# A change to a kernel

A Trainium2 kernel in Tile for eight cores. Each change is traced through the code before it is run; then its result is given, and at the end why.

## The inputs

From the reference program:

~~~python
kernel_name = 'mk_adaln_d1_jaxref_r8_b23a58'
~~~

The reference program's inputs, by name, type and shape, before any split over the cores:

~~~text
L0_attn_x: bfloat16 [2, 2048, 128]
L0_attn_Wi: bfloat16 [384, 128]
L0_attn_conv_w: bfloat16 [192, 1, 4]
L0_attn_conv_b: bfloat16 [192]
L0_attn_Wg: bfloat16 [384, 192]
L0_attn_bg: bfloat16 [384]
L0_attn_forget_base: bfloat16 [192]
L0_attn_Wo: bfloat16 [128, 192]
L0_ffn_centroids: bfloat16 [8, 128]
L0_ffn_ln_g: bfloat16 [8, 128]
L0_ffn_ln_b: bfloat16 [8, 128]
L0_ffn_w1: bfloat16 [8, 128, 512]
L0_ffn_b1: bfloat16 [8, 512]
L0_ffn_w2: bfloat16 [8, 512, 128]
L0_ffn_b2: bfloat16 [8, 128]
L0_c: bfloat16 [2, 128]
L0_wmod: bfloat16 [128, 768]
~~~

## The kernel

This version passes the check below.

~~~python
import math
import ml_dtypes
import numpy as np
import concourse.bass as bass
import concourse.tile as tile
from concourse import mybir
from concourse.libnrt import ArmIdentity
from concourse.kernels.custom_comms.operand import get_peer_info
F32 = mybir.dt.float32
F16 = mybir.dt.float16
I32 = mybir.dt.int32
BF = mybir.dt.bfloat16
AF = mybir.ActivationFunctionType
OP = mybir.AluOpType
ENG = mybir.EngineType
GROUPS = [list(range(8))]
D = 128
HID = 192
NT = 4
E = 8
FF = 512
EPS = 1e-5
WARM0 = 8
WARM1 = 0
WARM2 = 6
def input_shard_spec():
    return {
        "L0_attn_x": ("core_a", ("core_b", "hbm"), None),
        "L0_c": ("core_a", None),
    }
def _core_table():
    t = np.zeros((8, 128, 20), np.float32)
    for r in range(8):
        t[r, :, 0] = 0.0 if r % 4 == 0 else 1.0
        t[r, :, 1] = 0.0 if r % 4 == 3 else 1.0
        if r > 0:
            t[r, :, 2 + r - 1] = 1.0
            for j in range(3):
                t[r, 3 * (r - 1) + j, 16 + j] = 1.0
    return t.reshape(1024, 20)
def _consts_b():
    t = np.zeros((128, 288), np.float32)
    t[:, 0:128] = np.eye(128)
    t[:, 128:256] = np.triu(np.ones((128, 128)), 1)
    t[:, 256:288] = np.tile(np.arange(8) - 16, 4)[None, :]
    return t.astype(ml_dtypes.bfloat16)
def _consts_16():
    return np.eye(128, dtype=np.float16)
def _consts_f():
    t = np.zeros((128, 298), np.float32)
    t[:, 296] = np.arange(128) * 128 - 2048
    t[:, 297] = t[:, 296] + 127
    t[:, 0:8] = np.arange(8)[None, :] * 128 + np.arange(128)[:, None] - 2048
    t[:, 8:40] = np.tile(np.arange(8, 0, -1), 4)[None, :]
    t[:, 40:168] = np.eye(128)
    t[:, 168:296] = np.eye(128) - 1.0 / 128
    return t
def kernel(tc, ins, outs):
    nc = tc.nc
    x_in = ins["L0_attn_x"]
    Wi, conv_w, conv_b = ins["L0_attn_Wi"], ins["L0_attn_conv_w"], ins["L0_attn_conv_b"]
    Wg, bg, fb, Wo = ins["L0_attn_Wg"], ins["L0_attn_bg"], ins["L0_attn_forget_base"], ins["L0_attn_Wo"]
    cent, ln_g, ln_b = ins["L0_ffn_centroids"], ins["L0_ffn_ln_g"], ins["L0_ffn_ln_b"]
    w1, b1, w2, b2 = ins["L0_ffn_w1"], ins["L0_ffn_b1"], ins["L0_ffn_w2"], ins["L0_ffn_b2"]
    c_in, wmod_in = ins["L0_c"], ins["L0_wmod"]
    out = outs[0]
    core_d = nc.inline_tensor(_core_table(), name="core_c")
    cb_d = nc.inline_tensor(_consts_b(), name="consts_b")
    c16_d = nc.inline_tensor(_consts_16(), name="consts_16")
    iota_d = nc.inline_tensor((np.arange(1024) - 2048).astype(np.float16).reshape(1, 1024), name="iota_c")
    cf_d = nc.inline_tensor(_consts_f(), name="consts_f")
    sb_cm = tc.sbuf_pool(name="sb", bufs=1)
    ps_cm = tc.psum_pool(name="ps", bufs=1)
    with sb_cm as sb, ps_cm as ps, tc.manual_schedule(engines={ENG.PE, ENG.DVE, ENG.Activation, ENG.Pool}):
        V, A, T, G = nc.vector, nc.scalar, nc.tensor, nc.gpsimd
        def S(shape, dt, name):
            return sb.tile(shape, dt, name=name)
        def P(shape, dt, name, tag, bufs):
            return ps.tile(shape, dt, name=name, tag=tag, bufs=bufs)
        xf = x_in[:, :, :].flatten_outer_dims()
        DV = (0, 1, 3, 5, 7)
        x_sb = S([128, NT, D], BF, "x_sb")
        xhs = S([3, D], BF, "xhs")
        xh = S([24, D], BF, "xh")
        core = S([128, 20], F32, "core")
        c_col = S([128, 1], BF, "c_col")
        rf = S([3, 64], BF, "rf")
        rb = S([9, 128], BF, "rb")
        wi = S([128, 4, D], BF, "wi")
        cwb = S([128, HID, 4], BF, "cwb")
        wmod = S([128, 6 * D], BF, "wmod")
        wg = S([128, 3, HID], BF, "wg")
        wo = S([128, HID], BF, "wo")
        cstb = S([128, 288], BF, "cstb")
        id16 = S([128, 128], F16, "id16")
        iota = S([128, 1024], F16, "iota")
        cstf = S([128, 298], F32, "cstf")
        cg = S([24, D], BF, "cg")
        b1r = S([8, FF], BF, "b1r")
        b2r = S([8, D], BF, "b2r")
        w1_sb = S([128, E, FF], BF, "w1_sb")
        w2_sb = S([128, E, 4, D], BF, "w2_sb")
        epsc = S([128, 1], F32, "epsc")
        pre0 = S([128, 1], F32, "pre0")
        V.memset(epsc[:], EPS)
        ecol = S([128, 1], F32, "ecol")
        V.memset(ecol[:], math.e)
        zb = S([128, 512], BF, "zb")
        V.memset(zb[:], 0.0)
        one6 = S([128, 1], F32, "one6")
        V.memset(one6[:], 1.0 + 1e-6)
        st = S([128, NT + 1, 6], F32, "st")
        mv = S([128, NT + 1, 2], F32, "mv")
        pay = S([128, 4], F32, "pay")
        V.memset(pay[:], 0.0)
        onesb = S([128, 128], BF, "onesb")
        V.memset(onesb[:], 1.0)
        wgT_t = S([128, 384], F16, "wgT_t")
        V.memset(wgT_t[:], 0.0)
        z16 = S([128, 128], F16, "z16")
        V.memset(z16[:], 0.0)
        b2g = S([128, D], BF, "b2g")
        b2x = S([8, D], BF, "b2x")
        bz = S([128, 5, 4, 8], BF, "bz")
        allo = [S([128, 7, 2 * D], BF, "allo%d" % i) for i in range(2)]
        V.memset(allo[0][:], 0.0)
        dmy = P([128, 512], F32, "dmy", "y", 1)
        with nc.allow_non_contiguous_dma(reason="small parameter columns"):
            wiv = Wi[:, :].rearrange("(g r) d -> r g d", r=HID)
            wgv = Wg[:, :].rearrange("(g r) d -> r g d", r=HID)
            A.activation(pre0[:], epsc[:], AF.Sqrt)
            nc.sync.dma_start(out=x_sb[:], in_=xf[:, :].rearrange("(p i) d -> p i d", i=NT))
            nc.sync.dma_start(out=xhs[:], in_=xf[509:512, :])
            A.dma_start(out=c_col[:], in_=c_in[0, :].unsqueeze(1))
            A.dma_start(out=wi[:, 0:4:2, :], in_=wiv[0:128])
            A.dma_start(out=wi[0:64, 1:4:2, :], in_=wiv[128:192])
            pid_s = nc.sync.partition_id()
            nc.sync.dma_start(out=core[:], in_=core_d[bass.ds(pid_s * 128, 128), :])
            nc.sync.dma_start(out=wg[:, 0:2, :], in_=wgv[0:128])
            nc.sync.dma_start(out=wg[0:64, 2, :], in_=wgv[128:192, 0])
            nc.sync.dma_start(out=wg[64:128, 2, :], in_=wgv[128:192, 1])
            G.dma_start(out=cstb[:], in_=cb_d[:, :])
            G.dma_start(out=wmod[:, 0:384], in_=wmod_in[:, 0:384])
            G.dma_start(out=cwb[:].rearrange("p h k -> p (h k)"), in_=conv_w[:, :, :].rearrange("h o k -> o (h k)").broadcast_to((128, HID * 4)))
            with tc.collective(replica_groups=GROUPS, shared_outs=[xh[:]], sems=1, stream="halo") as cc:
                (recv,) = cc.sems
                inc = cc.remote_dma_broadcast_einops(xh[:], xhs[:], remote_sem=recv, repeat="R p f -> S (R p) f")
                cc.wait_inc(recv, inc, acquire=[xh[:]])
            nsc = S([128, 1], F32, "nsc")
            ex = S([128, 1], F32, "ex")
            V.bn_stats(out=st[:, 0, :], in_=x_sb[:, 0, :])
            V.bn_stats(out=st[:, 1, :], in_=x_sb[:, 1, :])
            V.tensor_scalar(nsc[:], c_col[:], -1.0, 80.0, op0=OP.mult, op1=OP.min)
            V.bn_stats(out=st[:, 2, :], in_=x_sb[:, 2, :])
            V.bn_stats(out=st[:, 3, :], in_=x_sb[:, 3, :])
            for i in range(NT):
                V.bn_aggr(out=mv[:, i, :], in_=st[:, i, :])
            G.tensor_tensor(ex[:], ecol[:], nsc[:], OP.pow)
            A.copy(allo[1][:], zb[:, 0:256].unsqueeze(1).broadcast_to((128, 7, 256)))
            nc.sync.dma_start(out=rb[0:3].rearrange("a (r b) -> a r b", r=2), in_=conv_b[:].rearrange("(a b) -> a b", b=64).unsqueeze(1).broadcast_to((3, 2, 64)))
            nc.sync.dma_start(out=rb[3:9].rearrange("a (r b) -> a r b", r=2), in_=bg[:].rearrange("(a b) -> a b", b=64).unsqueeze(1).broadcast_to((6, 2, 64)))
            nc.sync.dma_start(out=rf[:], in_=fb[:].rearrange("(a b) -> a b", b=64))
            nc.sync.dma_start(out=cstf[:], in_=cf_d[:, :])
            nc.sync.dma_start(out=wmod[:, 384:768], in_=wmod_in[:, 384:768])
            nc.sync.dma_start(out=wo[:], in_=Wo[:, :])
            nc.sync.dma_start(out=cg[0:8], in_=cent[:, :])
            nc.sync.dma_start(out=cg[8:16], in_=ln_g[:, :])
            nc.sync.dma_start(out=cg[16:24], in_=ln_b[:, :])
            w1v = w1[:, :, :].rearrange("e d f -> d e f")
            nc.sync.dma_start(out=w1_sb[:, 0:4, :], in_=w1v[:, 0:4, :])
            nc.sync.dma_start(out=w1_sb[:, 4:8, :], in_=w1v[:, 4:8, :])
            nc.sync.dma_start(out=id16[:], in_=c16_d[:, :])
            nc.sync.dma_start(out=b1r[:], in_=b1[:, :])
            nc.sync.dma_start(out=b2r[:], in_=b2[:, :])
            nc.sync.dma_start(out=w2_sb[:], in_=w2[:, :, :].rearrange("e (f c) d -> f e c d", c=4))
            nc.sync.dma_start(out=iota[:], in_=iota_d[:, :].broadcast_to((128, 1024)))
        identb = cstb[:, 0:128]
        utri = cstb[:, 128:256]
        ebase = cstb[:, 256:288]
        ident = cstf[:, 40:168]
        cmat = cstf[:, 168:296]
        def warm(n, src=None):
            for _ in range(n):
                if src is None:
                    T.matmul(dmy[:], zb[:, 0:128], zb[:], start=True, stop=True)
                else:
                    T.matmul(dmy[:], z16[:], src, start=True, stop=True)
        def tr(dst, src, k):
            T.transpose(dst, src, identb[0:k, 0:k])
        warm(WARM0)
        sg = S([128, 1], F32, "sg")
        shl = S([128, 2], BF, "shl")
        wiP = P([128, 4, 128], BF, "wiP", "t", 2)
        for a in (2, 0):
            tr(wiP[:, a, :], wi[:, a, :], 128)
        for a in (3, 1):
            for q in range(2):
                tr(wiP[:, a, q * 64:q * 64 + 64], wi[0:64, a, :], 64)
        sd1 = S([128, NT + 1], F32, "sd1")
        A.activation(sd1[:, 0:NT], mv[:, 0:NT, 1], AF.Sqrt, bias=epsc[:])
        wiT = S([128, 4 * 128], F16, "wiT")
        A.copy(wiT[:], wiP[:].rearrange("p a b -> p (a b)"))
        modp = P([128, 6, 2], F32, "modp", "t", 2)
        uTm = S([128, 4, 128], F16, "uTm")
        uTt = S([128, 4, 128], F16, "uTt")
        def tap_m(eng, k):
            eng.tensor_tensor(uTm[:, k, :], wiT[:, 256:384], cwb[:, 0:128, k], OP.mult)
        tap_m(G, 0)
        for k in (3, 2, 1, 0):
            G.tensor_tensor(uTt[:, k, :].rearrange("p (a b) -> p a b", a=2), wiT[:, 384:512].rearrange("p (a b) -> p a b", a=2),
                            cwb[:, 128:192, k].unsqueeze(1).broadcast_to((128, 2, 64)), OP.mult)
        G.memset(b2g[:], 0.0)
        G.memset(bz[:], 0.0)
        modc = S([128, 6], F32, "modc")
        r1 = S([128, NT + 1], F32, "r1")
        V.reciprocal(r1[:, 0:NT], sd1[:, 0:NT])
        ca1 = S([128, 1], F32, "ca1")
        xn = S([128, NT, D], BF, "xn")
        xnh = S([24, D], F32, "xnh")
        hT = S([128, 3 + 512], F16, "hT")
        xq = [P([128, 256], BF, "xp%d" % j, "m", 4) for j in range(2)]
        xp = [q[:].rearrange("p (a b) -> p a b", b=128) for q in xq]
        colp = P([128, 24], F32, "colp", "z", 1)
        xph = colp[:, 12:15]
        gp = P([128, 384], BF, "gp", "m", 4)
        gp2 = P([64, 384], BF, "gp2", "m", 4)
        small = [lambda: V.reciprocal(sg[:], sg[:]),
                 lambda: V.tensor_tensor(shl[:, 0:1], sg[:], c_col[:], OP.mult),
                 lambda: V.scalar_tensor_tensor(shl[:, 1:2], c_col[:], sg[:], shl[:, 0:1], op0=OP.mult, op1=OP.subtract),
                 lambda: V.bn_stats(out=st[0:24, NT, :], in_=xh[:])]
        V.tensor_scalar(sg[:], ex[:], 1.0, None, op0=OP.add)
        for i in range(NT):
            V.tensor_scalar(xn[:, i, :], x_sb[:, i, :], mv[:, i, 0:1], r1[:, i:i + 1], op0=OP.subtract, op1=OP.mult)
            tr(xq[i // 2][:, (i % 2) * 128:(i % 2) * 128 + 128], xn[:, i, :], 128)
            small[i]()
            if i == 2:
                for j in range(3):
                    T.matmul(modp[:, j, :], wmod[:, j * D:(j + 1) * D], shl[:], start=True, stop=True)
        V.tensor_reduce(out=modc[:, 0:3], in_=modp[:, 0:3], axis=mybir.AxisListType.X, op=OP.add)
        V.bn_aggr(out=mv[0:24, NT, :], in_=st[0:24, NT, :])
        V.tensor_scalar(ca1[:], modc[:, 1:2], 1.0, None, op0=OP.add)
        for a in range(3):
            tr(gp[:, a * 128:(a + 1) * 128], wg[:, a, 0:128], 128)
            tr(gp2[:, a * 128:(a + 1) * 128], wg[:, a, 128:192], 128)
        warm(WARM1)
        tap_m(V, 3)
        hTv = hT[:, 3:515].rearrange("d (p i) -> d i p", i=NT)
        A.activation(hTv[:, 0:2, :], xp[0], AF.Identity, scale=ca1[:], bias=modc[:, 0:1])
        V.tensor_scalar(hTv[:, 2:4, :], xp[1], ca1[:], modc[:, 0:1], op0=OP.mult, op1=OP.add)
        tap_m(V, 2)
        A.activation(sd1[0:24, NT:NT + 1], mv[0:24, NT, 1:2], AF.Sqrt, bias=epsc[0:24])
        tap_m(V, 1)
        wgT_m = S([128, 384], F16, "wgT_m")
        A.copy(wgT_t[0:64], gp2[:])
        ra = S([3, 2, 64], F32, "ra")
        A.activation(ra[:], rf[:].unsqueeze(1).broadcast_to((3, 2, 64)), AF.Softplus)
        A.activation(pre0[:], epsc[:], AF.Tanh)
        colv = S([128, 8], F32, "colv")
        cp3 = colp[:, 0:12].rearrange("p (a b) -> p a b", b=3)
        cv2 = colv[:].rearrange("p (a b) -> p a b", b=2)
        T.matmul(colp[:, 3:12], rb[:], identb[0:9, 0:9], start=True, stop=True)
        V.reciprocal(r1[0:24, NT:NT + 1], sd1[0:24, NT:NT + 1])
        V.tensor_copy(cv2[0:64, 1:4, :], cp3[0:64, 1:4, 0:3:2])
        V.tensor_copy(cv2[64:128, 1:4, :], cp3[64:128, 1:4, 1:3])
        V.tensor_copy(colv[64:128, 5:6], colp[64:128, 11:12])
        ca0 = S([128, 2], F32, "ca0")
        G.tensor_tensor(ca0[:, 0:1], ca1[:], core[:, 0:1], OP.mult)
        G.tensor_tensor(ca0[:, 1:2], modc[:, 0:1], core[:, 0:1], OP.mult)
        V.tensor_scalar(xnh[:], xh[:], mv[0:24, NT, 0:1], r1[0:24, NT:NT + 1], op0=OP.subtract, op1=OP.mult)
        def clampsign(dst, src, shape, nm):
            p = S(shape, F32, nm + "_p")
            n = S(shape, F32, nm + "_n")
            G.tensor_scalar(p[:], src, 0.25, -0.25, op0=OP.max, op1=OP.add)
            G.tensor_scalar(n[:], src, -0.25, None, op0=OP.min)
            G.tensor_scalar(dst, src, 0.0, 0.5, op0=OP.is_ge, op1=OP.mult)
            G.tensor_tensor(p[:], p[:], n[:], OP.add)
            G.tensor_tensor(dst, dst, p[:], OP.add)
        gah = S([128, 1], F32, "gah")
        clampsign(gah[:], modc[:, 2:3], [128, 1], "ga")
        G.tensor_scalar(gah[:], gah[:], 0.5, None, op0=OP.mult)
        wos16 = S([128, 256], F16, "wos16")
        G.tensor_scalar(wos16[:, 0:HID], wo[:], gah[:], None, op0=OP.mult)
        G.tensor_copy(wos16[:, HID:256], wos16[:, 128:HID])
        uP_m = P([128, 512], F32, "uP_m", "m", 4)
        uP_t = P([128, 512], F32, "uP_t", "m", 4)
        gP_m = P([128, 512], F32, "gP_m", "m", 4)
        gP_t = P([128, 512], F32, "gP_t", "m", 4)
        def conv(up_, w, ks=(3, 2, 1, 0)):
            for k in ks:
                T.matmul(up_[:, 3 - k:512], w[:, k, :], hT[:, 3:3 + 512 - (3 - k)], start=(k == 3), stop=(k == 0))
        def conv_halo(up_, w):
            for k in (0, 1, 2):
                T.matmul(up_[:, 0:3 - k], w[:, k, :], hT[:, k:3], start=(k == 0), stop=(k == 2))
        u_m = S([128, 512], F16, "u_m")
        u_t = S([128, 512], F16, "u_t")
        rows = S([128, 3, D], F32, "rows")
        sb_bc = rows[:, 0, :]
        hb = S([128, 3], F32, "hb")
        V.tensor_copy(wgT_m[:], gp[:])
        conv(uP_m, uTm)
        conv(uP_t, uTt, (3, 2))
        T.matmul(xph, xnh[:], core[0:24, 16:19], start=True, stop=True)
        conv(uP_t, uTt, (1, 0))
        V.tensor_scalar(u_m[:], uP_m[:], colv[:, 2:3], None, op0=OP.add)
        V.tensor_scalar(hT[:, 0:3], xph, ca0[:, 0:1], ca0[:, 1:2], op0=OP.mult, op1=OP.add)
        conv_halo(colp[:, 16:19], uTm)
        conv_halo(colp[:, 20:23], uTt)
        V.tensor_scalar(u_t[:], uP_t[:], colv[:, 3:4], None, op0=OP.add)
        V.tensor_scalar(hb[:], colv[:, 4:7], 0.5, None, op0=OP.mult)
        V.tensor_tensor(u_m[:, 0:3], colp[:, 16:19], u_m[:, 0:3], OP.add)
        V.tensor_tensor(u_t[:, 0:3], colp[:, 20:23], u_t[:, 0:3], OP.add)
        modq = dmy[:, 0:6].rearrange("p (a b) -> p a b", b=2)
        for j in range(3, 6):
            T.matmul(modq[:, j - 3, :], wmod[:, j * D:(j + 1) * D], shl[:], start=True, stop=True)
        rowp = P([128, 3, D], F32, "rowp", "t", 2)
        for k in range(2):
            T.matmul(rowp[:].rearrange("p a d -> p (a d)"), shl[:, k:k + 1].broadcast_to((128, 128)), wmod[:, 3 * D:6 * D],
                     start=(k == 0), stop=(k == 1))
        V.tensor_copy(rows[:], rowp[:])
        V.tensor_reduce(out=modc[:, 3:6], in_=modq, axis=mybir.AxisListType.X, op=OP.add)
        fP = [P([128, 512], F32, "fP0", "m", 4), P([128, 512], F32, "fP1", "m", 4), P([128, 512], F32, "fP2", "z", 1)]
        T.matmul(fP[0][:], wgT_m[:, 0:128], u_m[:], start=True, stop=False)
        T.matmul(fP[0][:], wgT_t[:, 0:128], u_t[:], start=False, stop=True)
        T.transpose(colp[:, 0:3], ra[:].rearrange("a b c -> a (b c)"), ident[0:3, 0:3])
        cgp = P([128, 24], BF, "cgp", "t", 2)
        tr(cgp[:], cg[:], 24)
        V.tensor_copy(cv2[0:64, 0:1, :], cp3[0:64, 0:1, 0:3:2])
        V.tensor_copy(cv2[64:128, 0:1, :], cp3[64:128, 0:1, 1:3])
        m4 = S([128, 2], F32, "m4")
        V.tensor_scalar(m4[:], colv[:, 0:2], -4.0, None, op0=OP.mult)
        cgT = S([128, 24], F32, "cgT")
        V.tensor_copy(cgT[:], cgp[:])
        T.matmul(fP[1][:], wgT_m[:, 256:384], u_m[:], start=True, stop=False)
        T.matmul(fP[1][:], wgT_t[:, 256:384], u_t[:], start=False, stop=True)
        T.matmul(fP[2][:], wgT_m[:, 128:256], u_m[:], start=True, stop=False)
        T.matmul(fP[2][:], wgT_t[:, 128:256], u_t[:], start=False, stop=True)
        T.matmul(gP_m[:], wiT[:, 0:128], hT[:, 3:515], start=True, stop=True)
        T.matmul(gP_t[:], wiT[:, 128:256], hT[:, 3:515], start=True, stop=True)
        T0 = S([128, 512], F32, "T0")
        T1 = S([128, 512], F32, "T1")
        T2 = S([128, 512], F16, "T2")
        al_m = S([128, 512], F32, "al_m")
        al_t = S([64, 512], F32, "al_t")
        sT = S([128, 2], F32, "sT")
        A.activation(T0[:], fP[0][:], AF.Tanh, scale=0.5, bias=hb[:, 0:1], accum_out=sT[:, 0:1])
        A.activation(al_m[:], T0[:], AF.Exp, scale=m4[:, 0:1], bias=m4[:, 0:1])
        A.activation(T1[:], fP[1][:], AF.Tanh, scale=0.5, bias=hb[:, 1:2], accum_out=sT[:, 1:2])
        A.activation(al_t[:], T1[0:64, :], AF.Exp, scale=m4[0:64, 1:2], bias=m4[0:64, 1:2])
        a2_m = S([128, 512], F32, "a2_m")
        a2_t = S([64, 512], F32, "a2_t")
        pl = S([128, 2], F32, "pl")
        aT = S([128, 2], F32, "aT")
        gb_bc = S([128, D], F32, "gb_bc")
        clampsign(gb_bc[:], rows[:, 2, :], [128, D], "gb")
        G.tensor_tensor(a2_m[:], al_m[:], al_m[:], OP.mult)
        G.tensor_tensor(a2_t[:], al_t[:], al_t[:], OP.mult)
        lnbT = S([128, 8], BF, "lnbT")
        V.tensor_copy(lnbT[:], cgT[:, 16:24])
        b1x = dmy[:, 0:32].rearrange("p (c e) -> p c e", e=8)
        for c in range(4):
            T.matmul(b1x[:, c, :], b1r[:, c::4], identb[0:8, 0:8], start=True, stop=False)
            for e in range(E):
                T.matmul(b1x[:, c, e:e + 1], w1_sb[:, e, c::4], lnbT[:, e:e + 1], start=False, stop=(e == E - 1))
        sst = S([128, 6], F32, "sst")
        smv = S([128, 2], F32, "smv")
        V.bn_stats(out=sst[:], in_=sb_bc)
        V.bn_aggr(out=smv[:], in_=sst[:])
        vse = S([128, 1], F32, "vse")
        V.tensor_scalar(vse[:], smv[:, 1:2], EPS, None, op0=OP.add)
        rm = S([128, 138], F32, "rm")
        rw = S([128, 10], F32, "rw")
        wcol = S([128, 1], F32, "wcol")
        G.tensor_scalar(wcol[:], modc[:, 4:5], 1.0, None, op0=OP.add)
        G.tensor_scalar(rw[:, 0:8], cgT[:, 0:8], wcol[:], None, op0=OP.mult)
        G.tensor_scalar(rw[:, 8:9], modc[:, 3:4], smv[:, 0:1], wcol[:], op0=OP.subtract, op1=OP.mult)
        G.tensor_scalar(rw[:, 8:9], rw[:, 8:9], 2.0 / D, None, op0=OP.mult)
        G.tensor_scalar(rw[:, 9:10], wcol[:], 1.0 / D, None, op0=OP.mult)
        xt_t = S([64, 512], F16, "xt_t")
        w1s = S([128, E, FF], BF, "w1s")
        def scale_w1(es):
            for e in es:
                V.tensor_scalar(w1s[:, e, :], w1_sb[:, e, :], cgT[:, 8 + e:9 + e], None, op0=OP.mult)
        scale_w1(range(0, 4))
        Ah_m = S([128, 2, 512], F16, "Ah_m")
        Ac_m, hl_m = Ah_m[:, 0, :], Ah_m[:, 1, :]
        hA_t = S([128, 512], F16, "hA_t")
        iu_m = S([128, 512], F16, "iu_m")
        iu_t = S([64, 512], F16, "iu_t")
        V.scalar_tensor_tensor(pl[:], sT[:], 512.0, m4[:], op0=OP.add, op1=OP.mult)
        A.activation(aT[:], pl[:], AF.Exp)
        A.activation(T2[:], fP[2][:], AF.Tanh, scale=0.5, bias=hb[:, 2:3])
        V.tensor_tensor_scan(Ac_m, al_m[:], zb[:], 1.0, OP.mult, OP.add)
        V.scalar_tensor_tensor(iu_t[:], T1[64:128, :], 1.0, u_t[64:128, :], op0=OP.add, op1=OP.mult)
        V.scalar_tensor_tensor(iu_m[:], T2[:], 1.0, u_m[:], op0=OP.add, op1=OP.mult)
        b1s = S([128, 4, 8], F32, "b1s")
        b1sb = S([128, E, 4], BF, "b1sb")
        nb1 = S([128, E, 4], F32, "nb1")
        V.tensor_copy(b1s[:], b1x)
        V.tensor_copy(b1sb[:].rearrange("p e c -> p c e"), b1s[:])
        V.tensor_scalar(nb1[:], b1sb[:], -1.0, None, op0=OP.mult)
        V.tensor_scalar(pay[:, 0:1], aT[:, 0:1], core[:, 1:2], None, op0=OP.mult)
        V.tensor_scalar(pay[64:128, 2:3], aT[0:64, 1:2], core[64:128, 1:2], None, op0=OP.mult)
        woT = S([128, 256], F16, "woT")
        rmps = S([128, 18], F32, "rmps")
        be_m = S([128, 512], F16, "be_m")
        be_t = S([64, 512], F16, "be_t")
        A.activation(be_m[:], a2_m[:], AF.Sqrt, scale=-1.0, bias=one6[:])
        A.activation(be_t[:], a2_t[:], AF.Sqrt, scale=-1.0, bias=one6[0:64])
        G.tensor_tensor(xt_t[:], iu_t[:], be_t[:], OP.mult)
        xt_m = S([128, 512], F16, "xt_m")
        G.tensor_scalar(rm[:, 0:128], rows[:, 1, :], 1.0, None, op0=OP.add)
        G.tensor_tensor(rm[:, 0:128], rm[:, 0:128], cmat, OP.mult)
        G.tensor_tensor(b2g[0:8], b2r[:], gb_bc[0:8], OP.mult)
        for e in (0, 1, 3, 5, 7, 2, 4, 6):
            G.tensor_tensor(w2_sb[:, e], w2_sb[:, e], gb_bc[:].unsqueeze(1).broadcast_to((128, 4, D)), OP.mult)
        V.tensor_tensor(xt_m[:], iu_m[:], be_m[:], OP.mult)
        V.tensor_tensor_scan(hl_m, al_m[:], xt_m[:], 0.0, OP.mult, OP.add)
        V.tensor_tensor_scan(hA_t[0:64, :], al_t[:], xt_t[:], 0.0, OP.mult, OP.add)
        g_m = S([128, 512], F16, "g_m")
        g_t = S([128, 512], F16, "g_t")
        A.activation(g_m[:], gP_m[:], AF.Gelu)
        A.activation(g_t[:], gP_t[:], AF.Gelu)
        rmp = P([128, 18], F32, "rmp", "t", 2)
        T.matmul(rmp[:, 0:10], cmat, rw[:], start=True, stop=True)
        T.matmul(rmp[:, 10:18], modc[:, 3:4].broadcast_to((128, 128)), cgT[:, 0:8], start=True, stop=True)
        wop = P([128, 256], F16, "wop", "t", 2)
        T.transpose(wop[:, 0:128], wos16[:, 0:128], id16[:])
        T.transpose(wop[:, 128:256], wos16[:, 128:256], id16[:])
        A.copy(woT[:], wop[:])
        A.copy(rmps[:], rmp[:])
        A.copy(rm[:, 128:138], rmps[:, 0:10])
        A.activation(pre0[:], epsc[:], AF.Sqrt)
        warm(4, hl_m)
        V.tensor_scalar(pay[:, 1:2], hl_m[:, 511:512], core[:, 1:2], None, op0=OP.mult)
        V.tensor_scalar(pay[64:128, 3:4], hA_t[0:64, 511:512], core[64:128, 1:2], None, op0=OP.mult)
        rec = S([128, 8, 4], F32, "rec")
        with tc.collective(replica_groups=GROUPS, shared_outs=[rec[:]], sems=1, stream="carry") as cc:
            (recv,) = cc.sems
            inc = cc.remote_dma_broadcast_einops(rec[:], pay[:], remote_sem=recv, repeat="R p f -> S p R f")
            cc.wait_inc(recv, inc, acquire=[rec[:]])
        gh_m = S([128, 512], F16, "gh_m")
        gA_m = S([128, 512], F16, "gA_m")
        ght = S([128, 512], F16, "ght")
        V.tensor_tensor(gh_m[:], g_m[:], hl_m, OP.mult)
        V.tensor_tensor_scan(hA_t[64:128, :], al_t[:], zb[0:64, :], 1.0, OP.mult, OP.add)
        V.tensor_tensor(gA_m[:], g_m[:], Ac_m, OP.mult)
        V.tensor_tensor(ght[:], g_t[:], hA_t[:], OP.mult)
        for e in range(4, 6):
            A.activation(w1s[:, e, :], w1_sb[:, e, :], AF.Copy, scale=cgT[:, 8 + e:9 + e])
        def tk(t, i):
            return t[:].rearrange("c (p i) -> c p i", i=NT)[:, :, i]
        zT = P([128, NT, 128], F32, "zT", "m", 4)
        def perm(t):
            return t[:].rearrange("c (p i) -> c i p", i=NT)
        zP = [P([128, 2, D], F32, "zP0", "z", 1), P([128, 2, D], F32, "zP1", "m", 4)]
        for j in range(2):
            T.matmul(zP[j][:], identb, x_sb[:, 2 * j:2 * j + 2, :], start=True, stop=False)
            for q in range(2):
                T.matmul(zP[j][:, q, :], tk(gh_m, 2 * j + q), woT[:, 0:128], start=False, stop=False)
        T.matmul(zT[:], woT[:, 0:128], perm(gh_m), start=True, stop=False)
        for i in range(NT):
            T.matmul(zT[:, i, :], x_sb[:, i, :], identb, start=False, stop=False)
        pre = S([128, 2, 8], F32, "pre")
        for j in range(2):
            V.tensor_tensor_scan(pre[:, j], rec[:, :, 2 * j], rec[:, :, 2 * j + 1], 0.0, OP.mult, OP.add)
        hin = S([128, 2], F32, "hin")
        hj = S([128, 2, 8], F32, "hj")
        for j in range(2):
            V.scalar_tensor_tensor(hj[:, j], pre[:, j], 1.0, core[:, 2:10], op0=OP.mult, op1=OP.mult, accum_out=hin[:, j:j + 1])
        woh = S([128, D], F16, "woh")
        V.tensor_scalar(woh[:], woT[:, 0:128], hin[:, 0:1], None, op0=OP.mult)
        V.tensor_scalar(woT[64:128, 128:256], woT[64:128, 128:256], hin[64:128, 1:2], None, op0=OP.mult)
        for k, e in enumerate(DV):
            V.tensor_copy(bz[:, k, :, e], b1sb[:, e, :])
        scale_w1(range(6, 8))
        T.matmul(zT[:], woh[:], perm(gA_m), start=False, stop=False)
        T.matmul(zT[:], woT[:, 128:256], perm(ght), start=False, stop=True)
        for j in range(2):
            for q in range(2):
                T.matmul(zP[j][:, q, :], tk(gA_m, 2 * j + q), woh[:], start=False, stop=False)
            for q in range(2):
                T.matmul(zP[j][:, q, :], tk(ght, 2 * j + q), woT[:, 128:256], start=False, stop=(q == 1))
        zTs = S([128, NT, 128], F32, "zTs")
        A.copy(zTs[:, 0:2, :], zT[:, 0:2, :])
        A.copy(zTs[:, 2:4, :], zT[:, 2:4, :])
        def z(i):
            return zP[i // 2][:, i % 2, :]
        x1 = S([128, NT, D], F32, "x1")
        st2 = S([128, NT, 6], F32, "st2")
        mv2 = S([128, NT, 2], F32, "mv2")
        sd2 = S([128, NT], F32, "sd2")
        r2 = S([128, NT], F32, "r2")
        aP = [P([128, 2, 138], F32, "aP%d" % j, "m", 4) for j in range(2)]
        for i in range(NT):
            T.matmul(aP[i // 2][:, i % 2, :], zTs[:, i, :], rm[:], start=True, stop=True)
        bxp = P([8, D], F32, "bxp", "t", 2)
        for k, e in enumerate(DV):
            for c in range(4):
                T.matmul(bxp[:], bz[:, k, c, :], w2_sb[:, e, c, :], start=(k == 0 and c == 0), stop=(k == 4 and c == 3))
        for i in range(NT):
            V.bn_stats(out=st2[:, i, :], in_=z(i))
            if i:
                V.bn_aggr(out=mv2[:, i - 1, :], in_=st2[:, i - 1, :])
        cm = S([128, NT, 10], F32, "cm")
        V.bn_aggr(out=mv2[:, 3, :], in_=st2[:, 3, :])
        V.tensor_copy(cm[:, 0:2, :], aP[0][:, :, 128:138])
        A.activation(sd2[:], mv2[:, :, 1], AF.Sqrt, bias=epsc[:])
        ea2 = S([128, NT], F32, "ea2")
        sqj = S([128, 128], F32, "sqj")
        for i in range(2):
            A.activation(sqj[:], aP[i // 2][:, i % 2, 0:D], AF.Square, scale=float(D) ** -0.5, accum_out=ea2[:, i:i + 1])
        V.reciprocal(r2[:], sd2[:])
        V.tensor_copy(cm[:, 2:4, :], aP[1][:, :, 128:138])
        for i in range(2, 4):
            A.activation(sqj[:], aP[i // 2][:, i % 2, 0:D], AF.Square, scale=float(D) ** -0.5, accum_out=ea2[:, i:i + 1])
        ma2 = S([128, NT], F32, "ma2")
        aff = S([128, NT, E], F32, "aff")
        mu3 = S([128, NT], F32, "mu3")
        mx = S([128, NT], F32, "mx")
        h2 = S([128, NT, D], F32, "h2")
        ohb = S([128, NT, E], BF, "ohb")
        xn3 = S([128, NT, D], BF, "xn3")
        r3 = S([128, NT], F32, "r3")
        t3 = S([128, NT], F32, "t3")
        slm = S([128, NT, E], F32, "slm")
        slot = S([128, NT], F32, "slot")
        sd3 = S([128, NT], F32, "sd3")
        nmr = S([128, NT], F32, "nmr")
        cnts = S([128, E], F32, "cnts")
        slot16 = S([128, NT], F16, "slot16")
        def mod2(i):
            V.scalar_tensor_tensor(h2[:, i, :], aP[i // 2][:, i % 2, 0:D], r2[:, i:i + 1], sb_bc, op0=OP.mult, op1=OP.add)
        V.tensor_tensor(aff[:], cm[:, :, 0:8], r2[:].unsqueeze(2).broadcast_to((128, NT, E)), OP.mult)
        V.tensor_tensor(ma2[:], cm[:, :, 9], cm[:, :, 9], OP.mult)
        V.tensor_tensor(mu3[:], cm[:, :, 9], r2[:], OP.mult)
        V.tensor_tensor(aff[:], aff[:], rmps[:, 10:18].unsqueeze(1).broadcast_to((128, NT, E)), OP.add)
        V.tensor_scalar(mu3[:], mu3[:], smv[:, 0:1], None, op0=OP.add)
        for j in range(2):
            A.copy(x1[:, 2 * j:2 * j + 2, :], zP[j][:])
        V.tensor_reduce(out=mx[:], in_=aff[:], axis=mybir.AxisListType.X, op=OP.max)
        V.tensor_tensor(t3[:], ea2[:], ma2[:], OP.subtract)
        V.tensor_tensor(ohb[:], aff[:], mx[:].unsqueeze(2).broadcast_to((128, NT, E)), OP.is_ge)
        ohf = ohb[:].rearrange("p i e -> p (i e)")
        slp = P([128, 40], F32, "slp", "y", 1)
        T.matmul(slp[:, 0:32], onesb[:], ebase, start=True, stop=False)
        T.matmul(slp[:, 0:32], utri, ohf, start=False, stop=False)
        T.matmul(slp[:, 8:32], onesb[:], ohf[:, 0:24], start=False, stop=False)
        T.matmul(slp[:, 16:32], onesb[:], ohf[:, 0:16], start=False, stop=False)
        T.matmul(slp[:, 24:32], onesb[:], ohf[:, 0:8], start=False, stop=True)
        for i in range(NT):
            T.matmul(slp[:, 32:40], onesb[:], ohb[:, i, :], start=(i == 0), stop=(i == NT - 1))
        dm2 = P([128, 512], F32, "dm2", "t", 2)
        for _ in range(4):
            T.matmul(dm2[:], zb[:, 0:128], zb[:], start=True, stop=True)
        V.tensor_tensor(t3[:], t3[:], r2[:], OP.mult)
        mod2(0)
        V.tensor_tensor(t3[:], t3[:], cm[:, :, 8], OP.add)
        V.tensor_tensor(t3[:], t3[:], r2[:], OP.mult)
        A.activation(sd3[:], t3[:], AF.Sqrt, bias=vse[:])
        mod2(1)
        V.tensor_tensor(slm[:], slp[:, 0:32].rearrange("p (i e) -> p i e", i=NT), ohb[:], OP.mult)
        V.reciprocal(r3[:], sd3[:])
        V.tensor_reduce(out=slot[:], in_=slm[:], axis=mybir.AxisListType.X, op=OP.min)
        V.tensor_copy(cnts[:], slp[:, 32:40])
        V.scalar_tensor_tensor(nmr[:], mu3[:], -1.0, r3[:], op0=OP.mult, op1=OP.mult)
        V.tensor_copy(slot16[:], slot[:])
        gh2 = S([128, NT, D], F32, "gh2")
        res = S([128, NT, D], F32, "res")
        alp = S([128, NT], F32, "alp")
        ea = S([128, NT], F32, "ea")
        cnt = S([128, 1], I32, "cnt")
        xs = S([128, 1024], BF, "xs")
        xsP = [P([128, 512], F32, "xsP", "t", 2) for h in range(2)]
        srP = P([128, 512], F32, "srP", "z", 1)
        for i in range(NT):
            T.matmul(srP[:, i * 128:(i + 1) * 128], slot16[:, i:i + 1].broadcast_to((128, 128)), id16[:],
                     start=True, stop=True)
        for h in range(2):
            for i in range(NT):
                pm = sb.tile([128, 512], BF, name="pm", bufs=8)
                (G if h == 1 and i == NT - 1 else V).tensor_scalar(pm[:], iota[:, h * 512:(h + 1) * 512], slot[:, i:i + 1], None, op0=OP.is_equal)
                if h == 0 and i < 2:
                    mod2(2 + i)
                if h == 0 and i == 3:
                    V.tensor_tensor(b2x[:], bxp[:], b2g[0:8], OP.add)
                if h == 0:
                    A.activation(xn3[:, i, :], h2[:, i, :], AF.Identity, scale=r3[:, i:i + 1], bias=nmr[:, i:i + 1])
                T.matmul(xsP[h][:], xn3[:, i, :], pm[:], start=(i == 0), stop=(i == NT - 1))
            if h == 0:
                A.copy(xs[:, 0:512], xsP[0][:])
        sr = S([128, 512], F16, "sr")
        G.tensor_tensor(gh2[:], h2[:], gb_bc[:].unsqueeze(1).broadcast_to((128, NT, D)), OP.mult)
        G.tensor_tensor(res[:], gh2[:], x1[:], OP.add)
        V.tensor_copy(sr[:], srP[:])
        A.activation(ea[:], mx[:], AF.Tanh, scale=0.5)
        A.copy(xs[:, 512:1024], xsP[1][:])
        ohd8 = S([8, 512], F16, "ohd8")
        ohT = S([8, 512], BF, "ohT")
        pts = [S([128, 512], BF, "pt%d" % e) for e in range(E)]
        ys = S([128, E, D], BF, "ys")
        hps, hcs, ysP = {}, {}, {}
        def up(e):
            hps[e] = P([128, 4, 128], F32, "hp", "m", 4)
            for c in range(4):
                T.matmul(hps[e][:, c, :], w1s[:, e, c::4], xs[:, e * 128:(e + 1) * 128], start=True, stop=True)
        def relu(e):
            hcs[e] = sb.tile([128, 4, 128], BF, name="hc", bufs=8)
            if e in DV:
                V.tensor_tensor(hcs[e][:], hps[e][:], nb1[:, e, :].unsqueeze(2).broadcast_to((128, 4, 128)), OP.max)
            else:
                for c in range(4):
                    A.activation(hcs[e][:, c, :], hps[e][:, c, :], AF.Relu, bias=b1s[:, c, e:e + 1])
        def down(e):
            k = e // 2
            if e % 2 == 0:
                ysP[k] = P([128, 2, D], F32, "ysP", "t", 2)
            for c in range(4):
                T.matmul(ysP[k][:, e % 2, :], hcs[e][:, c, :], w2_sb[:, e, c, :], start=(c == 0), stop=(c == 3))
            if e % 2:
                (V.tensor_copy if k == 2 else A.copy)(ys[:, 2 * k:2 * k + 2, :], ysP[k][:])
        def pt(e):
            V.tensor_scalar(pts[e][:], sr[:], cstf[:, e:e + 1], None, op0=OP.is_equal)
        oP = [P([128, 2, D], F32, "oP0", "z", 1), P([128, 2, D], F32, "oP1", "y", 1)]
        def back(i, es, last):
            for e in es:
                T.matmul(oP[i // 2][:, i % 2, :], pts[e][:, i * 128:(i + 1) * 128], ys[:, e, :], start=False,
                         stop=(last and e == es[-1] and i % 2 == 1))
        for e in (7, 6, 5):
            G.tensor_scalar(pts[e][:], sr[:], cstf[:, e:e + 1], None, op0=OP.is_equal)
        V.tensor_scalar(ohd8[:], sr[0:8], cstf[0:8, 296:297], cstf[0:8, 297:298], op0=OP.max, op1=OP.min)
        up(0)
        relu(0)
        up(1)
        relu(1)
        up(2)
        relu(2)
        up(3)
        V.tensor_tensor(ohT[:], ohd8[:], sr[0:8], OP.is_equal)
        relu(3)
        down(0)
        up(4)
        relu(4)
        pt(0)
        pt(1)
        down(1)
        up(5)
        pt(2)
        pt(3)
        relu(5)
        down(2)
        up(6)
        down(3)
        relu(6)
        up(7)
        relu(7)
        for i in range(NT):
            T.matmul(oP[i // 2][:, i % 2, :], ohT[:, i * 128:(i + 1) * 128], b2x[:], start=(i % 2 == 0), stop=False)
        down(4)
        for i in range(NT):
            back(i, (0, 1, 2, 3), False)
        pt(4)
        V.tensor_scalar(alp[:], ea[:], 0.5, 0.5, op0=OP.mult, op1=OP.add)
        V.tensor_reduce(out=cnt[:], in_=cnts[:], axis=mybir.AxisListType.X, op=OP.max)
        down(5)
        down(6)
        down(7)
        for i in range(NT):
            back(i, (4, 5), False)
        for i in range(NT):
            back(i, (6, 7), True)
        cmax = nc.values_load(cnt[0:1, 0:1], min_val=0, max_val=512)
        with tc.If(cmax > 128):
            x3p = P([128, NT, 128], BF, "x3p", "t", 2)
            for i in range(NT):
                tr(x3p[:, i, :], xn3[:, i, :], 128)
            x3T = S([128, NT * 128], BF, "x3T")
            nc.vector.tensor_copy(x3T[:], x3p[:].rearrange("d i p -> d (i p)"))
            ohd = S([128, NT, E], F32, "ohd")
            V.tensor_tensor(ohd[:], ohb[:], cstf[:, 8:40].rearrange("p (i e) -> p i e", i=NT), OP.mult)
            m2 = S([128, NT], F32, "m2")
            V.tensor_reduce(out=m2[:], in_=ohd[:], axis=mybir.AxisListType.X, op=OP.max)
            ohb32 = S([128, NT, E], F32, "ohb32")
            V.tensor_tensor(ohb32[:], ohd[:], m2[:].unsqueeze(2).broadcast_to((128, NT, E)), OP.is_equal)
            acc = S([128, NT, D], F32, "acc")
            nc.vector.memset(acc[:], 0.0)
            for e in range(E):
                hcs = []
                for c in range(4):
                    hp = P([128, 512], F32, "hpd", "m", 4)
                    nc.tensor.matmul(hp[:], w1s[:, e, c::4], x3T[:], start=True, stop=True)
                    hc = sb.tile([128, 512], BF, name="hcd", bufs=4)
                    nc.vector.tensor_scalar(hc[:], hp[:], b1s[:, c, e:e + 1], 0.0, op0=OP.add, op1=OP.max)
                    hcs.append(hc)
                op_ = P([128, NT, D], F32, "op_", "t", 2)
                for i in range(NT):
                    for c in range(4):
                        nc.tensor.matmul(op_[:, i, :], hcs[c][:, i * 128:(i + 1) * 128], w2_sb[:, e, c, :],
                                         start=(c == 0), stop=False)
                    nc.tensor.matmul(op_[:, i, :], identb[:, e:e + 1].broadcast_to((128, 128)), b2g[:], start=False, stop=True)
                for i in range(NT):
                    nc.vector.scalar_tensor_tensor(acc[:, i, :], op_[:, i, :], ohb32[:, i, e:e + 1], acc[:, i, :],
                                                   op0=OP.mult, op1=OP.add)
            for j in range(2):
                V.tensor_copy(oP[j][:], acc[:, 2 * j:2 * j + 2, :])
        fins = [S([128, 2, D], BF, "fin%d" % i) for i in range(2)]
        for i in range(NT):
            V.scalar_tensor_tensor(fins[i // 2][:, i % 2, :], oP[i // 2][:, i % 2, :], alp[:, i:i + 1], res[:, i, :], op0=OP.mult, op1=OP.add)
        place = {}
        for k in range(128):
            a = ArmIdentity(k, n=128)
            place[a.logical] = a.pa
        pieces = [(j, h) for j in range(2) for h in range(2)]
        with tc.collective(replica_groups=GROUPS, shared_outs=[a[:] for a in allo], sems=4, stream="gather") as cc:
            recvs = cc.sems
            for arm in tc.SwitchCoreId([ENG.Pool], n=128):
                r = arm.logical % 8
                base = arm.logical - r
                if r == 0:
                    cc.wait_entry_barrier(synchronizes=[a[:] for a in allo])
                    total = 0
                    for q in range(1, 8):
                        total += bin(get_peer_info(place[base + q], arm.pa).peer_dma_mask).count("1")
                    for n, (j, h) in enumerate(pieces):
                        cc.wait_inc(recvs[n], total, acquire=[allo[j][h * 64:h * 64 + 64]])
                else:
                    pi = get_peer_info(arm.pa, place[base])
                    for n, (j, h) in enumerate(pieces):
                        cc.remote_dma(allo[j][h * 64:h * 64 + 64, r - 1, :], fins[j][h * 64:h * 64 + 64].rearrange("p i d -> p (i d)"),
                                      remote_sem=recvs[n], pid=pi.peer_pid, routing_id=pi.peer_routing_id,
                                      dma_engine_mask=pi.peer_dma_mask)
        ov = out[:, :, :].flatten_outer_dims().rearrange("(r p i) d -> p r i d", p=128, i=NT)
        for j in range(2):
            A.dma_start(out=ov[:, 0, 2 * j:2 * j + 2, :], in_=fins[j][:])
        for j, h in pieces:
            nc.sync.dma_start(out=ov[h * 64:h * 64 + 64, 1:8, 2 * j:2 * j + 2, :],
                              in_=allo[j][h * 64:h * 64 + 64].rearrange("p r (i d) -> p r i d", d=D))
~~~

## The check

Each version is built for the chip and then run in the instruction-level simulator with its race detector on. The run must end, and the outputs must be finite and agree with the reference within bounds. A version can fail by a data race, a semaphore race, a deadlock, NaN or inf, wrong values, a read of memory that it has not written, or a refusal by the build. The simulator fills memory that was never written with NaN and refuses most reads of bytes that still belong to an earlier tile. Tile gives a tile its slot at its first write; tiles of one tag take their slots in the order in which the code first writes them, while other ready work may be reordered; a deadlock over slots is found when the kernel is built.

## Change 1, to the kernel above

~~~diff
--- before.py
+++ after.py
@@ -216,7 +216,8 @@
         V.reciprocal(r1[:, 0:NT], sd1[:, 0:NT])
         ca1 = S([128, 1], F32, "ca1")
         xn = S([128, NT, D], BF, "xn")
-        xnh = S([24, D], F32, "xnh")
+        xnh = S([24, D], F16, "xnh")
+        sel = S([24, 3], F16, "sel")
         hT = S([128, 3 + 512], F16, "hT")
         xq = [P([128, 256], BF, "xp%d" % j, "m", 4) for j in range(2)]
         xp = [q[:].rearrange("p (a b) -> p a b", b=128) for q in xq]
@@ -264,6 +265,7 @@
         V.tensor_copy(cv2[64:128, 1:4, :], cp3[64:128, 1:4, 1:3])
         V.tensor_copy(colv[64:128, 5:6], colp[64:128, 11:12])
         ca0 = S([128, 2], F32, "ca0")
+        G.tensor_copy(sel[:], core[0:24, 16:19])
         G.tensor_tensor(ca0[:, 0:1], ca1[:], core[:, 0:1], OP.mult)
         G.tensor_tensor(ca0[:, 1:2], modc[:, 0:1], core[:, 0:1], OP.mult)
         V.tensor_scalar(xnh[:], xh[:], mv[0:24, NT, 0:1], r1[0:24, NT:NT + 1], op0=OP.subtract, op1=OP.mult)
@@ -299,16 +301,25 @@
         V.tensor_copy(wgT_m[:], gp[:])
         conv(uP_m, uTm)
         conv(uP_t, uTt, (3, 2))
-        T.matmul(xph, xnh[:], core[0:24, 16:19], start=True, stop=True)
+        T.matmul(xph, xnh[:], sel[:], start=True, stop=True)
         conv(uP_t, uTt, (1, 0))
         V.tensor_scalar(u_m[:], uP_m[:], colv[:, 2:3], None, op0=OP.add)
         V.tensor_scalar(hT[:, 0:3], xph, ca0[:, 0:1], ca0[:, 1:2], op0=OP.mult, op1=OP.add)
         conv_halo(colp[:, 16:19], uTm)
-        conv_halo(colp[:, 20:23], uTt)
+        conv_halo(colp[:, 19:22], uTt)
         V.tensor_scalar(u_t[:], uP_t[:], colv[:, 3:4], None, op0=OP.add)
+        hcor = S([128, 6], F16, "hcor")
+        V.tensor_copy(hcor[:], colp[:, 16:22])
         V.tensor_scalar(hb[:], colv[:, 4:7], 0.5, None, op0=OP.mult)
-        V.tensor_tensor(u_m[:, 0:3], colp[:, 16:19], u_m[:, 0:3], OP.add)
-        V.tensor_tensor(u_t[:, 0:3], colp[:, 20:23], u_t[:, 0:3], OP.add)
+        fP = [P([128, 512], F32, "fP0", "m", 4), P([128, 512], F32, "fP1", "m", 4), P([128, 512], F32, "fP2", "z", 1)]
+        GC = (0, 256, 128)
+        def fmain(k):
+            T.matmul(fP[k][:], wgT_m[:, GC[k]:GC[k] + 128], u_m[:], start=True, stop=False)
+        def frest(k):
+            T.matmul(fP[k][:], wgT_t[:, GC[k]:GC[k] + 128], u_t[:], start=False, stop=False)
+            T.matmul(fP[k][:, 0:3], wgT_m[:, GC[k]:GC[k] + 128], hcor[:, 0:3], start=False, stop=False)
+            T.matmul(fP[k][:, 0:3], wgT_t[:, GC[k]:GC[k] + 128], hcor[:, 3:6], start=False, stop=True)
+        fmain(0)
         modq = dmy[:, 0:6].rearrange("p (a b) -> p a b", b=2)
         for j in range(3, 6):
             T.matmul(modq[:, j - 3, :], wmod[:, j * D:(j + 1) * D], shl[:], start=True, stop=True)
@@ -316,11 +327,9 @@
         for k in range(2):
             T.matmul(rowp[:].rearrange("p a d -> p (a d)"), shl[:, k:k + 1].broadcast_to((128, 128)), wmod[:, 3 * D:6 * D],
                      start=(k == 0), stop=(k == 1))
+        frest(0)
         V.tensor_copy(rows[:], rowp[:])
         V.tensor_reduce(out=modc[:, 3:6], in_=modq, axis=mybir.AxisListType.X, op=OP.add)
-        fP = [P([128, 512], F32, "fP0", "m", 4), P([128, 512], F32, "fP1", "m", 4), P([128, 512], F32, "fP2", "z", 1)]
-        T.matmul(fP[0][:], wgT_m[:, 0:128], u_m[:], start=True, stop=False)
-        T.matmul(fP[0][:], wgT_t[:, 0:128], u_t[:], start=False, stop=True)
         T.transpose(colp[:, 0:3], ra[:].rearrange("a b c -> a (b c)"), ident[0:3, 0:3])
         cgp = P([128, 24], BF, "cgp", "t", 2)
         tr(cgp[:], cg[:], 24)
@@ -330,10 +339,12 @@
         V.tensor_scalar(m4[:], colv[:, 0:2], -4.0, None, op0=OP.mult)
         cgT = S([128, 24], F32, "cgT")
         V.tensor_copy(cgT[:], cgp[:])
-        T.matmul(fP[1][:], wgT_m[:, 256:384], u_m[:], start=True, stop=False)
-        T.matmul(fP[1][:], wgT_t[:, 256:384], u_t[:], start=False, stop=True)
-        T.matmul(fP[2][:], wgT_m[:, 128:256], u_m[:], start=True, stop=False)
-        T.matmul(fP[2][:], wgT_t[:, 128:256], u_t[:], start=False, stop=True)
+        fmain(1)
+        frest(1)
+        fmain(2)
+        frest(2)
+        V.tensor_tensor(u_m[:, 0:3], hcor[:, 0:3], u_m[:, 0:3], OP.add)
+        V.tensor_tensor(u_t[:, 0:3], hcor[:, 3:6], u_t[:, 0:3], OP.add)
         T.matmul(gP_m[:], wiT[:, 0:128], hT[:, 3:515], start=True, stop=True)
         T.matmul(gP_t[:], wiT[:, 128:256], hT[:, 3:515], start=True, stop=True)
         T0 = S([128, 512], F32, "T0")
@@ -380,7 +391,6 @@
         def scale_w1(es):
             for e in es:
                 V.tensor_scalar(w1s[:, e, :], w1_sb[:, e, :], cgT[:, 8 + e:9 + e], None, op0=OP.mult)
-        scale_w1(range(0, 4))
         Ah_m = S([128, 2, 512], F16, "Ah_m")
         Ac_m, hl_m = Ah_m[:, 0, :], Ah_m[:, 1, :]
         hA_t = S([128, 512], F16, "hA_t")
@@ -390,16 +400,12 @@
         A.activation(aT[:], pl[:], AF.Exp)
         A.activation(T2[:], fP[2][:], AF.Tanh, scale=0.5, bias=hb[:, 2:3])
         V.tensor_tensor_scan(Ac_m, al_m[:], zb[:], 1.0, OP.mult, OP.add)
+        V.tensor_tensor_scan(hA_t[64:128, :], al_t[:], zb[0:64, :], 1.0, OP.mult, OP.add)
         V.scalar_tensor_tensor(iu_t[:], T1[64:128, :], 1.0, u_t[64:128, :], op0=OP.add, op1=OP.mult)
         V.scalar_tensor_tensor(iu_m[:], T2[:], 1.0, u_m[:], op0=OP.add, op1=OP.mult)
         b1s = S([128, 4, 8], F32, "b1s")
         b1sb = S([128, E, 4], BF, "b1sb")
         nb1 = S([128, E, 4], F32, "nb1")
-        V.tensor_copy(b1s[:], b1x)
-        V.tensor_copy(b1sb[:].rearrange("p e c -> p c e"), b1s[:])
-        V.tensor_scalar(nb1[:], b1sb[:], -1.0, None, op0=OP.mult)
-        V.tensor_scalar(pay[:, 0:1], aT[:, 0:1], core[:, 1:2], None, op0=OP.mult)
-        V.tensor_scalar(pay[64:128, 2:3], aT[0:64, 1:2], core[64:128, 1:2], None, op0=OP.mult)
         woT = S([128, 256], F16, "woT")
         rmps = S([128, 18], F32, "rmps")
         be_m = S([128, 512], F16, "be_m")
@@ -415,6 +421,11 @@
             G.tensor_tensor(w2_sb[:, e], w2_sb[:, e], gb_bc[:].unsqueeze(1).broadcast_to((128, 4, D)), OP.mult)
         V.tensor_tensor(xt_m[:], iu_m[:], be_m[:], OP.mult)
         V.tensor_tensor_scan(hl_m, al_m[:], xt_m[:], 0.0, OP.mult, OP.add)
+        V.tensor_copy(b1s[:], b1x)
+        V.tensor_copy(b1sb[:].rearrange("p e c -> p c e"), b1s[:])
+        V.tensor_scalar(nb1[:], b1sb[:], -1.0, None, op0=OP.mult)
+        V.tensor_scalar(pay[:, 0:1], aT[:, 0:1], core[:, 1:2], None, op0=OP.mult)
+        V.tensor_scalar(pay[64:128, 2:3], aT[0:64, 1:2], core[64:128, 1:2], None, op0=OP.mult)
         V.tensor_tensor_scan(hA_t[0:64, :], al_t[:], xt_t[:], 0.0, OP.mult, OP.add)
         g_m = S([128, 512], F16, "g_m")
         g_t = S([128, 512], F16, "g_t")
@@ -442,10 +453,10 @@
         gA_m = S([128, 512], F16, "gA_m")
         ght = S([128, 512], F16, "ght")
         V.tensor_tensor(gh_m[:], g_m[:], hl_m, OP.mult)
-        V.tensor_tensor_scan(hA_t[64:128, :], al_t[:], zb[0:64, :], 1.0, OP.mult, OP.add)
         V.tensor_tensor(gA_m[:], g_m[:], Ac_m, OP.mult)
         V.tensor_tensor(ght[:], g_t[:], hA_t[:], OP.mult)
-        for e in range(4, 6):
+        scale_w1(range(0, 1))
+        for e in (3, 4, 5):
             A.activation(w1s[:, e, :], w1_sb[:, e, :], AF.Copy, scale=cgT[:, 8 + e:9 + e])
         def tk(t, i):
             return t[:].rearrange("c (p i) -> c p i", i=NT)[:, :, i]
@@ -472,7 +483,7 @@
         V.tensor_scalar(woT[64:128, 128:256], woT[64:128, 128:256], hin[64:128, 1:2], None, op0=OP.mult)
         for k, e in enumerate(DV):
             V.tensor_copy(bz[:, k, :, e], b1sb[:, e, :])
-        scale_w1(range(6, 8))
+        scale_w1((1, 2, 6))
         T.matmul(zT[:], woh[:], perm(gA_m), start=False, stop=False)
         T.matmul(zT[:], woT[:, 128:256], perm(ght), start=False, stop=True)
         for j in range(2):
@@ -503,6 +514,7 @@
                 V.bn_aggr(out=mv2[:, i - 1, :], in_=st2[:, i - 1, :])
         cm = S([128, NT, 10], F32, "cm")
         V.bn_aggr(out=mv2[:, 3, :], in_=st2[:, 3, :])
+        scale_w1((7,))
         V.tensor_copy(cm[:, 0:2, :], aP[0][:, :, 128:138])
         A.activation(sd2[:], mv2[:, :, 1], AF.Sqrt, bias=epsc[:])
         ea2 = S([128, NT], F32, "ea2")
~~~

### Trace

1. The diff, hunk by hunk.
 - `xnh` becomes F16, and a new tile `sel` [24,3] F16 appears.
 - `G.tensor_copy(sel[:], core[0:24, 16:19])` joins the Pool queue.
 - The halo matmul into `xph` (colp 12:15, tag z) uses `sel`.
 - The second `conv_halo` target moves from colp 20:23 to 19:22. New `hcor` [128,6] F16 copies colp 16:22. The `u_m`/`u_t` fix-ups leave this place. `fP` (tags m, m, z) is created earlier, and `fmain(0)` and `frest(0)` surround the modq and rowp matmuls.
 - `fmain`/`frest` for 1 and 2 follow the `cgT` copy, then the `u_m`/`u_t` fix-ups.
 - `scale_w1(range(0, 4))` goes. The upper `hA_t` scan moves up. The `b1s`, `b1sb`, `nb1` and two `pay` writes move below the `hl_m` scan.
 - `w1s` is now scaled as 0 on Vector, 3, 4, 5 on Scalar, 1, 2, 6 on Vector, and 7 on Vector after the last `bn_aggr`.

2. Halo selection. Is `sel` written before the matmul reads it, and by which name? Pool's copy writes all 24 rows and 3 columns, its source `core` comes whole from one DMA, and Tile gives the matmul a wait on that write. Its entries are 0 or 1, exact in F16. `xnh` is written as [24,128] by the existing `tensor_scalar`, so all 24 contraction rows exist. Both operands are now F16. The product is [128,3] in fp32 PSUM, then rounded into F16 `hT[:, 0:3]` as before; the extra rounding is about 2^-11. Pool touches only SBUF here, which matters because the Trainium skill's PSUM page says GpSimd cannot access PSUM.

3. colp columns. Does the move to 19:22 overlap 16:19 or lose a sum? For k=0 the write is 3 columns with start, k=1 writes 2, k=2 writes 1. The first group covers 16, 17, 18 and ends before the second group starts at 19, 20, 21. The second start clears the bank's bits, but by the PSUM page only bits are cleared, not data, and group one has no later matmul. `hcor` reads 16..21, every one of which is written; with the old 20:23 placement column 19 would have been a hole. The later transpose into colp 0:3 changes none of these columns.

4. Accumulation in fP. `fmain(k)` writes 512 columns with start=True. Then `frest(k)` adds `wgT_t` x `u_t` over 512, then two 3-column products over columns 0:3 with start=False. Between `fmain(0)` and `frest(0)` the PE writes `modq` (tag y) and `rowp` (tag t), each with start. Could they clear fP[0]'s bits? The three tags hold different banks, and a start clears only the bank of its own output, so columns 0:512 of fP[0] stay marked and the rest adds.
 The stop flag falls only on columns 0:3. The PSUM page states that last_mm has no observable effect on hardware, so columns 3:512 are complete there too; reads by `A.activation(T0...)` depend on all four matmuls.

5. Arithmetic of the gate. Before: W(u+corr). Now: `wgT_m`·u_m + `wgT_t`·u_t + `wgT_m`·hcor[0:3] + `wgT_t`·hcor[3:6], which is the same sum provided `u_m` is still uncorrected when read. Program order puts both fix-ups after `frest(2)`, so k=0, 1, 2 all read uncorrected values, and the Vector fix-up waits for those PE reads through Tile's write-after-read tracking. `GC = (0, 256, 128)` reproduces the old column triples. No double correction arises. `iu_m` and `iu_t` come later on Vector, so they see the corrected columns.

6. Slots and possible cycles. First writes of tag m up to gP_t: xq0, xq1, gp, gp2, uP_m, uP_t, fP0, fP1, gP_m, gP_t; the order is unchanged. fP0 and fP1 want slots whose tiles are done: gp, last read by `V.tensor_copy(wgT_m[:], gp[:])`, which is ahead of `u_m` on Vector, and gp2, read by Scalar's `wgT_t` copy. gP_m and gP_t take the slots of uP_m and uP_t, read long before.
 fP2 shares tag z, one slot, with colp. Its first write is `fmain(2)`; colp's last readers are the two `cv2[..., 0:1, :]` copies, placed before `cgT` on Vector, and `hcor` before them. Does Vector wait on PE before those reads? It waits for `rowp`, `modq`, the ra transpose and `cgp`, all ahead of `fmain(1)` in PE order. `frest(0)`, ahead of them too, needs `u_t` and `hcor`, which are ahead of `rows` on Vector. The fix-up that waits for `frest(2)` comes after every colp read. No cycle.

7. The delayed b1x read. `b1x` is dmy[:,0:32]. Could a warm matmul overwrite it before `V.tensor_copy(b1s[:], b1x)`? The next writer of dmy is `warm(4, hl_m)`, emitted after the copy, so it must wait for it. That copy follows the `hl_m` scan, which the warm needs anyway, so nothing circles. `nb1`, `bz` and the relu biases read far later.

8. The pay and hA_t moves. Both `pay` products still precede the `carry` broadcast and depend on `aT`, written by Scalar from `pl` earlier. The upper scan reads `al_t` and `zb[0:64]`, both starting at partition 0, and writes hA_t[64:128]; no other instruction writes those rows, and `ght` reads all rows after both scans. Vector inputs starting in different quadrants could hang by the Trainium skill's VectorE page; here the two inputs agree.

9. w1s coverage. 0; 3, 4, 5; 1, 2, 6; 7 makes each e in 0..7 once. `up(0)` and the conditional branch come after all of them. Each uses cgT column 8+e, from 8 to 15, written by the cgT copy. `scale_w1((7,))` sits between `bn_aggr` and the `cm` copy and touches neither; it only delays the `cm` copy.

10. Weighing. No race, slot cycle, unwritten read or illegal operand was found. Space: `xnh` halves, while `sel` and `hcor` are a few bytes. Remaining exposure is rounding in three tokens per core, which could in principle flip a close routing choice. The riskiest new access is the split accumulation with 3-column tails in fP, closed by `start=True` covering all 512 columns first and by the fix-ups placed after `frest(2)`. The forecast is a pass.

Verdict before the run: it passes the check (chance of passing: 89 in 100).

### Result

The version passed the check.

## Why change 1 passed

A near version read memory that it had not written, or went out of bounds:

~~~text
concourse.bass_interp.WorkerFailure: Worker process crashed during simulation: 1 (exit code 1), 2 (exit code 1), 3 (exit code 1), 4 (exit code 1), 5 (exit code 1), 6 (exit code 1), 7 (exit code 1), 8 (exit code 1)
Worker 1 raised RuntimeError: Attempt to read data for psum tensor colp_239 (id: 6) accessed memory that's partially uninitialized
(The other workers' errors are in this exception's `raised`, and on stderr.)
~~~

From that version to this one:

~~~diff
--- before.py
+++ after.py
@@ -307,8 +307,8 @@
         V.tensor_scalar(hT[:, 0:3], xph, ca0[:, 0:1], ca0[:, 1:2], op0=OP.mult, op1=OP.add)
         conv_halo(colp[:, 16:19], uTm)
-        conv_halo(colp[:, 20:23], uTt)
+        conv_halo(colp[:, 19:22], uTt)
         V.tensor_scalar(u_t[:], uP_t[:], colv[:, 3:4], None, op0=OP.add)
-        hcor = S([128, 8], F16, "hcor")
-        V.tensor_copy(hcor[:], colp[:, 16:24])
+        hcor = S([128, 6], F16, "hcor")
+        V.tensor_copy(hcor[:], colp[:, 16:22])
         V.tensor_scalar(hb[:], colv[:, 4:7], 0.5, None, op0=OP.mult)
         fP = [P([128, 512], F32, "fP0", "m", 4), P([128, 512], F32, "fP1", "m", 4), P([128, 512], F32, "fP2", "z", 1)]
@@ -319,5 +319,5 @@
             T.matmul(fP[k][:], wgT_t[:, GC[k]:GC[k] + 128], u_t[:], start=False, stop=False)
             T.matmul(fP[k][:, 0:3], wgT_m[:, GC[k]:GC[k] + 128], hcor[:, 0:3], start=False, stop=False)
-            T.matmul(fP[k][:, 0:3], wgT_t[:, GC[k]:GC[k] + 128], hcor[:, 4:7], start=False, stop=True)
+            T.matmul(fP[k][:, 0:3], wgT_t[:, GC[k]:GC[k] + 128], hcor[:, 3:6], start=False, stop=True)
         fmain(0)
         modq = dmy[:, 0:6].rearrange("p (a b) -> p a b", b=2)
@@ -345,5 +345,5 @@
         frest(2)
         V.tensor_tensor(u_m[:, 0:3], hcor[:, 0:3], u_m[:, 0:3], OP.add)
-        V.tensor_tensor(u_t[:, 0:3], hcor[:, 4:7], u_t[:, 0:3], OP.add)
+        V.tensor_tensor(u_t[:, 0:3], hcor[:, 3:6], u_t[:, 0:3], OP.add)
         T.matmul(gP_m[:], wiT[:, 0:128], hT[:, 3:515], start=True, stop=True)
         T.matmul(gP_t[:], wiT[:, 128:256], hT[:, 3:515], start=True, stop=True)
~~~

The delicate place is the packed halo copy `V.tensor_copy(hcor[:], colp[:, 16:22])`. It reads six PSUM columns of `colp`, and only columns that have been written under this tile may be read.

`conv_halo` writes `up_[:, 0:3 - k]` for k = 0, 1, 2, so its widest write is three columns. With targets `colp[:, 16:19]` and `colp[:, 19:22]`, the columns 16, 17, 18 and 19, 20, 21 are all written, and the copy spans exactly those.

The near version kept the second target at `colp[:, 20:23]` and copied `colp[:, 16:24]`. Of those eight columns, 19 and 23 have no writer under this tile, and the run stopped with "psum tensor colp_239 ... partially uninitialized". The tensor and the differing lines fit only that copy; the rule comes from the message.

The later consumers follow the packing: `hcor[:, 3:6]` feeds both `frest` and the `u_t` fix-up. The sum holds because `fmain` starts all 512 columns with `start=True`, every later matmul into the same `fP[k]` uses `start=False`, and the fix-ups of `u_m` and `u_t` stand after `frest(2)`, so no halo term enters twice. By the PSUM page of the Trainium skill, a start clears written-bits for its own bank only, so the matmuls into `modq` and `rowp` in between do not disturb `fP[0]`.

On a chip. No chip run of this version is shown, and a pass in the simulator leaves that open.

The trace in hindsight. The forecast was right. Step 3 decided it: it listed columns 16 to 21 as written and saw that the old placement would leave column 19 a hole, which is half of the near version's fault (23 is the other unwritten column). Steps 4 and 5 closed the accumulation and the double correction. Step 9 is false in "it only delays the `cm` copy": `scale_w1((7,))` stands on the in-order Vector queue and so delays every later Vector instruction too, such as `V.reciprocal(r2[:], sd2[:])`; nothing in the verdict depends on it. Step 6 is false in calling `frest(0)` "ahead of them too": it stands after the `modq` and `rowp` matmuls and ahead only of the ra transpose and `cgp`. Its list of waits before the `colp` reads also goes too far, because Vector waits for `cgp` only at the `cgT` copy, after those reads. There is still no cycle. Step 10 is too narrow in "three tokens per core": the changed rounding enters at the first three columns, but the `hl_m`, `Ac_m` and `hA_t` scans and the `carry` broadcast take it on to later tokens and later cores. The pass settles the rounding doubt of step 10 for the check's inputs, and the slot doubt of step 6 for this build.

To carry over. When separate PSUM column reads are merged into one wider copy, list the columns that each instruction writes under that tile before the copy and require the copied range to contain no column outside that list.
